# A change to a kernel

A Trainium2 kernel in Tile for eight cores. Each change is traced through the code before it is run; then its result is given, and at the end why.

## The inputs

From the reference program:

~~~python
kernel_name = 'mk_seq_preln_d1_jaxref_r4_102af7'
~~~

The reference program's inputs, by name, type and shape, before any split over the cores:

~~~text
L0_attn_x: bfloat16 [8, 512, 256]
L0_attn_qkv_w: bfloat16 [768, 256]
L0_attn_out_w: bfloat16 [256, 256]
L0_ffn_w1_w: bfloat16 [1024, 256]
L0_ffn_w1_s: bfloat16 [1024]
L0_ffn_w2_w: bfloat16 [1024, 256]
L0_ffn_w2_s: bfloat16 [1024]
L0_ffn_h1_w: bfloat16 [1024, 1024]
L0_ffn_h1_s: bfloat16 [1024]
L0_ffn_h2_w: bfloat16 [1024, 1024]
L0_ffn_h2_s: bfloat16 [1024]
L0_ffn_w3_w: bfloat16 [256, 1024]
L0_ffn_w3_s: bfloat16 [256]
~~~

## The kernel

This version passes the check below. Lines that stand in the diff are not repeated here, as marked.

~~~python
import numpy as np
import concourse.bass as bass
import concourse.tile as tile
# ... lines 4 to 9 stand in the diff
def input_shard_spec():
    return {
        "L0_attn_x": (ALL, None, None),
        "L0_ffn_w1_w": (ALL, None),
        "L0_ffn_w1_s": (ALL,),
        "L0_ffn_w2_w": (ALL, None),
        "L0_ffn_w2_s": (ALL,),
        "L0_ffn_h1_w": (ALL, None),
        "L0_ffn_h1_s": (ALL,),
        "L0_ffn_h2_w": (ALL, None),
        "L0_ffn_h2_s": (ALL,),
        "L0_ffn_w3_w": (None, ALL),
    }
def _constants():
    import ml_dtypes
    ident = np.eye(128, dtype=np.float32)
    perm = np.zeros((128, 256), np.float32)
    for h in range(8):
        for d in range(16):
            perm[16 * h + d, 32 * h + d] = 1.0
        for i in range(8):
            perm[16 * h + 2 * i + 1, 32 * h + 16 + 2 * i] = -1.0
            perm[16 * h + 2 * i, 32 * h + 16 + 2 * i + 1] = 1.0
    p = np.arange(128)
    jm = ((p[:, None] // 32 == p[None, :] // 32) & (p[:, None] % 16 == p[None, :] % 16)).astype(np.float32)
    diag = (p[:, None] <= p[None, :]).astype(np.float32)
    prev = (p[:, None] >= p[None, :]).astype(np.float32)
    prev0 = np.maximum(prev, (p[:, None] < 4).astype(np.float32))
    inv = (1.0 / np.float32(10000.0) ** (np.arange(0, 16, 2, dtype=np.float32) / np.float32(16))).astype(np.float32)
    ang = (np.arange(512, dtype=np.float32)[None, :] * inv[p % 8][:, None]).astype(np.float32)
    trig = np.where((p % 32 < 16)[:, None], np.cos(ang), np.sin(ang)).astype(np.float32)
    t, h = np.arange(4), np.arange(16)
    km = (4 * t[None, :, None] + p[:, None, None] // 32 == h[None, None, :]).astype(np.float32)
    km = np.repeat(km[..., None], 4, 3).reshape(128, 256)
# ... lines 44 to 50 stand in the diff
    out = outs[0]
    x = ins["L0_attn_x"]
    c1, c2 = _constants()
    c1_d = nc.inline_tensor(c1, name="const_first")
    c2_d = nc.inline_tensor(c2, name="const_second")
    groups = [list(range(8))]
    from contextlib import ExitStack
    with ExitStack() as es:
        sb = es.enter_context(tc.sbuf_pool(name="sb", bufs=1))
        wk = es.enter_context(tc.sbuf_pool(name="wk", bufs=2))
        pS = es.enter_context(tc.psum_pool(name="pS", bufs=2))
        pO = es.enter_context(tc.psum_pool(name="pO", bufs=2))
        pG = es.enter_context(tc.psum_pool(name="pG", bufs=2))
        def big(name):
            return pS.tile([128, 2, 512], F32, name=name, tag="s")
        def one(name, shape=(128, 512), dt=F32):
            return pG.tile(list(shape), dt, name=name, tag="g")
        def acc(name, shape=(128, 512), dt=F32):
            return pO.tile(list(shape), dt, name=name, tag="o")
# ... lines 70 to 141 stand in the diff
        hA = sb.tile([128, 8, 512], BF, name="hA")
        hB = sb.tile([128, 8, 512], BF, name="hB")
        hC = sb.tile([128, 8, 512], BF, name="hC")
        ob = sb.tile([128, 4, 256], BF, name="ob")
        send1 = sb.tile([128, 4, 128], BF, name="send1")
        send2 = sb.tile([128, 8, 128], BF, name="send2")
        send3 = sb.tile([128, 10, 128], BF, name="send3")
# ... lines 149 to 236 stand in the diff
            nc.tensor.matmul(ps[:], lhsT=sel, rhs=v1[:, 0, :, :].rearrange("p h d -> p (h d)"), start=True, stop=True)
            nc.vector.tensor_tensor(out=vg[:], in0=ps[:], in1=vmask, op=ALU.mult)
        def globals_p():
            ps = one("pg", (64, 256))
# ... lines 241 to 321 stand in the diff
                ps = big("ph")
                for j in range(2):
                    for kt in range(8):
                        nc.tensor.matmul(ps[:, j, 0:n], lhsT=ev[:, 2 * mp + j, kt, :], rhs=src[:, kt, tok], start=kt == 0, stop=kt == 7)
                nc.scalar.activation(out=dst[:, 2 * mp : 2 * mp + 2, tok], in_=ps[:, :, 0:n], func=ACT.Gelu)
        def last(hf):
            for t in (2 * hf, 2 * hf + 1):
                ps = one("pl", (128, 256))
                for kt in range(8):
# ... lines 331 to 353 stand in the diff
        layer(every3, hB, hC, slice(256, 512))
        last(1)
        allo = sb.tile([128, 8, 1024], BF, name="allo")
        with tc.collective(replica_groups=groups, shared_outs=[allo[:]], sems=1) as cc:
            inc = cc.remote_dma_broadcast_einops(allo[:], ob[:].rearrange("p a b -> p (a b)"), remote_sem=cc.sems[0], repeat="R p f -> S p R f")
            cc.wait_inc(cc.sems[0], inc, acquire=[allo[:]])
        for r in range(8):
            eng = nc.sync if r % 2 else nc.scalar
            eng.dma_start(out=out[r].rearrange("(t p) e -> p t e", p=128), in_=allo[:, r, :].rearrange("p (t e) -> p t e", t=4))
~~~

## The check

Each version is built for the chip and then run in the instruction-level simulator with its race detector on. The run must end, and the outputs must be finite and agree with the reference within bounds. A version can fail by a data race, a semaphore race, a deadlock, NaN or inf, wrong values, a read of memory that it has not written, or a refusal by the build. The simulator fills memory that was never written with NaN and refuses most reads of bytes that still belong to an earlier tile. Tile gives a tile its slot at its first write; tiles of one tag take their slots in the order in which the code first writes them, while other ready work may be reordered; a deadlock over slots is found when the kernel is built.

## Change 1, to the kernel above

~~~diff
--- before.py
+++ after.py
@@ -4,6 +4,8 @@
 from concourse import mybir
 BF = mybir.dt.bfloat16
 F32 = mybir.dt.float32
+I32 = mybir.dt.int32
+E = mybir.EngineType
 ACT = mybir.ActivationFunctionType
 ALU = mybir.AluOpType
 ALL = ("core_a", "core_b", "hbm")
@@ -44,7 +46,8 @@
     vm = np.repeat((p[:, None] // 4 == h[None, :]).astype(np.float32)[..., None], 17, 2).reshape(128, 272)
     sel = (p[:, None] == (np.arange(64) % 4)[None, :]).astype(np.float32)
     first = np.concatenate([ident, perm * 0.25, perm], 1)
-    second = np.concatenate([trig, jm, diag, prev0, diag, prev, diag, prev, diag, km, vm, sel], 1)
+    ones = np.ones((128, 128), np.float32)
+    second = np.concatenate([trig, jm, diag, prev0, diag, prev, diag, prev, diag, km, vm, sel, ones], 1)
     return first.astype(ml_dtypes.bfloat16), second.astype(ml_dtypes.bfloat16)
 def kernel(tc, ins, outs):
     nc = tc.nc
@@ -70,72 +73,59 @@
         k1 = sb.tile([128, 640], BF, name="k1")
         xt = sb.tile([128, 4, 256], BF, name="xt")
         wq = sb.tile([128, 6, 256], BF, name="wq")
-        k2 = sb.tile([128, c2.shape[1]], BF, name="k2")
+        k2 = sb.tile([128, 640], BF, name="k2")
+        k3 = sb.tile([128, c2.shape[1] - 640], BF, name="k3")
         w12 = sb.tile([128, 2, 256], BF, name="w12")
         h1n = sb.tile([128, 1024], BF, name="h1n")
         h2n = sb.tile([128, 1024], BF, name="h2n")
         w3n = sb.tile([128, 2, 128], BF, name="w3n")
-        scl = sb.tile([128, 6], BF, name="scl")
+        scl = sb.tile([128, 4], BF, name="scl")
+        scl3 = sb.tile([128, 2], BF, name="scl3")
         wo = sb.tile([128, 2, 256], BF, name="wo")
         xr = x[0].rearrange("(t p) e -> p t e", p=128)
         wqr = ins["L0_attn_qkv_w"].rearrange("(t p) e -> p t e", p=128)
         nc.sync.dma_start(out=xt[:, 0:2, :], in_=xr[:, 0:2, :])
         nc.scalar.dma_start(out=k1[:], in_=c1_d[:, :])
         nc.sync.dma_start(out=wq[:, 0:4, :], in_=wqr[:, 0:4, :])
-        nc.scalar.dma_start(out=k2[:, 0:640], in_=c2_d[:, 0:640])
+        nc.scalar.dma_start(out=k2[:], in_=c2_d[:, 0:640])
         nc.sync.dma_start(out=xt[:, 2:4, :], in_=xr[:, 2:4, :])
         nc.sync.dma_start(out=wq[:, 4:6, :], in_=wqr[:, 4:6, :])
+        for i, n in enumerate(["w1_s", "w2_s", "h1_s", "h2_s"]):
+            nc.gpsimd.dma_start(out=scl[:, i : i + 1], in_=ins["L0_ffn_" + n].rearrange("(p o) -> p o", o=1))
+        nc.sync.dma_start(out=k3[:], in_=c2_d[:, 640:])
         nc.sync.dma_start(out=w12[:, 0, :], in_=ins["L0_ffn_w1_w"][:, :])
         nc.sync.dma_start(out=w12[:, 1, :], in_=ins["L0_ffn_w2_w"][:, :])
-        nc.gpsimd.dma_start(out=h1n[:], in_=ins["L0_ffn_h1_w"][:, :])
-        for i, n in enumerate(["w1_s", "w2_s", "h1_s", "h2_s"]):
-            nc.gpsimd.dma_start(out=scl[:, i : i + 1], in_=ins["L0_ffn_" + n].rearrange("(p o) -> p o", o=1))
-        nc.sync.dma_start(out=k2[:, 640:], in_=c2_d[:, 640:])
+        nc.sync.dma_start(out=h1n[:], in_=ins["L0_ffn_h1_w"][:, :])
         nc.sync.dma_start(out=h2n[:], in_=ins["L0_ffn_h2_w"][:, :])
         nc.sync.dma_start(out=w3n[:], in_=ins["L0_ffn_w3_w"].rearrange("(t p) e -> p t e", p=128))
-        nc.sync.dma_start(out=scl[:, 4:6], in_=ins["L0_ffn_w3_s"].rearrange("(t p) -> p t", p=128))
+        nc.sync.dma_start(out=scl3[:], in_=ins["L0_ffn_w3_s"].rearrange("(t p) -> p t", p=128))
         nc.sync.dma_start(out=wo[:], in_=ins["L0_attn_out_w"].rearrange("(t p) e -> p t e", p=128))
         ident = k1[:, 0:128]
         perms = [k1[:, 128:384], k1[:, 384:640]]
         trig = k2[:, 0:512]
         jm = k2[:, 512:640]
-        maskA = k2[:, 640 : 640 + 384]
-        maskB = k2[:, 1024:1536]
-        kmask = k2[:, 1536:1792].rearrange("p (t h g) -> p t h g", t=4, h=16)
-        vmask = k2[0:64, 1792:2064]
-        sel = k2[:, 2064:2128]
+        maskA = k3[:, 0:384]
+        maskB = k3[:, 384:896]
+        kmask = k3[:, 896:1152].rearrange("p (t h g) -> p t h g", t=4, h=16)
+        vmask = k3[0:64, 1152:1424]
+        sel = k3[:, 1424:1488]
+        ones = k3[:, 1488:1616]
         halfc = sb.tile([128, 4], F32, name="halfc")
         nc.gpsimd.memset(halfc[:], -0.5)
-        def layernorm(src, dst, n):
-            st = wk.tile([128, n, 6], F32, name="st")
-            mv = wk.tile([128, n, 2], F32, name="mv")
-            rs = wk.tile([128, n], F32, name="rs")
-            for i in range(n):
-                nc.vector.bn_stats(out=st[:, i, :], in_=src(i))
-                nc.vector.bn_aggr(out=mv[:, i, :], in_=st[:, i, :])
-            nc.vector.tensor_scalar(out=rs[:], in0=mv[:, :, 1], scalar1=1e-5, scalar2=None, op0=ALU.add)
-            nc.gpsimd.tensor_tensor(out=rs[:], in0=rs[:], in1=halfc[:, 0:n], op=ALU.pow)
-            for i in range(n):
-                nc.vector.tensor_scalar(
-                    out=dst(i), in0=src(i), scalar1=mv[:, i, 0:1], scalar2=rs[:, i : i + 1],
-                    op0=ALU.subtract, op1=ALU.mult,
-                )
-        def transposes(ps, blocks):
-            for i, b in enumerate(blocks):
-                nc.tensor.transpose(ps[:, i, :], b, ident)
         wqT = sb.tile([128, 2, 2, 512], BF, name="wqT")
         wvT = sb.tile([128, 2, 256], BF, name="wvT")
         woT = sb.tile([128, 2, 256], BF, name="woT")
         xn = sb.tile([128, 4, 256], BF, name="xn")
-        xnT = sb.tile([128, 2, 512], BF, name="xnT")
+        xnT = [sb.tile([128, 2, 256], BF, name=f"xnT{i}") for i in range(2)]
         qT = sb.tile([128, 4, 512], BF, name="qT")
         kR = sb.tile([128, 4, 512], BF, name="kR")
         kT = sb.tile([128, 4, 512], BF, name="kT")
         v1 = sb.tile([128, 4, 16, 17], BF, name="v1")
-        nc.gpsimd.memset(v1[:, :, :, 16:17], 1.0)
         kg = sb.tile([128, 4, 16, 4], BF, name="kg")
         vg = sb.tile([64, 272], BF, name="vg")
         pgs = sb.tile([64, 256], BF, name="pgs")
+        on = sb.tile([128, 4, 256], BF, name="on")
+        rc = sb.tile([128, 4, 16], F32, name="rc")
         x2 = sb.tile([128, 4, 256], F32, name="x2")
         xn2 = sb.tile([128, 4, 256], BF, name="xn2")
         xn2T = sb.tile([128, 2, 512], BF, name="xn2T")
@@ -149,88 +139,122 @@
         every1 = sb.tile([128, 8, 4, 128], BF, name="every1")
         every2 = sb.tile([128, 8, 8, 128], BF, name="every2")
         every3 = sb.tile([128, 8, 10, 128], BF, name="every3")
-        sclf = sb.tile([128, 6], F32, name="sclf")
-        def attn_weights():
-            for qk in range(2):
-                ps = big("pw")
-                for kt in range(2):
-                    for fb in range(2):
-                        nc.tensor.matmul(
-                            ps[:, kt, fb * 256 : fb * 256 + 256], lhsT=wq[:, 2 * qk + fb, kt * 128 : kt * 128 + 128],
-                            rhs=perms[qk], start=True, stop=True,
-                        )
-                for kt in range(2):
-                    if qk == 0:
-                        nc.scalar.copy(out=wqT[:, qk, kt, :], in_=ps[:, kt, :])
-                    else:
-                        nc.vector.tensor_copy(out=wqT[:, qk, kt, :], in_=ps[:, kt, :])
+        sclf = sb.tile([128, 4], F32, name="sclf")
+        sclf3 = sb.tile([128, 2], F32, name="sclf3")
+        def stats(src, n, tag):
+            st = wk.tile([128, n, 6], F32, name="st", tag="st" + tag)
+            mv = wk.tile([128, n, 2], F32, name="mv", tag="mv" + tag)
+            rs = wk.tile([128, n], F32, name="rs", tag="rs" + tag)
+            for i in range(n):
+                nc.vector.bn_stats(out=st[:, i, :], in_=src(i))
+            for i in range(n):
+                nc.vector.bn_aggr(out=mv[:, i, :], in_=st[:, i, :])
+            nc.vector.tensor_scalar(out=rs[:], in0=mv[:, :, 1], scalar1=1e-5, scalar2=None, op0=ALU.add)
+            nc.gpsimd.tensor_tensor(out=rs[:], in0=rs[:], in1=halfc[:, 0:n], op=ALU.pow)
+            return mv, rs
+        def normalize(src, dst, mv, rs, n):
+            for i in range(n):
+                nc.vector.tensor_scalar(
+                    out=dst(i), in0=src(i), scalar1=mv[:, i, 0:1], scalar2=rs[:, i : i + 1],
+                    op0=ALU.subtract, op1=ALU.mult,
+                )
+        def transposes(ps, blocks):
+            for i, b in enumerate(blocks):
+                nc.tensor.transpose(ps[:, i, :], b, ident)
+        def qk_weights(qk):
+            ps = big("pw")
+            for kt in range(2):
+                for fb in range(2):
+                    nc.tensor.matmul(
+                        ps[:, kt, fb * 256 : fb * 256 + 256], lhsT=wq[:, 2 * qk + fb, kt * 128 : kt * 128 + 128],
+                        rhs=perms[qk], start=True, stop=True,
+                    )
+            return ps
+        def v_weights():
             ps = one("pwv", (128, 4, 128), BF)
             transposes(ps, [wq[:, 4 + fb, kt * 128 : kt * 128 + 128] for kt in range(2) for fb in range(2)])
             nc.scalar.copy(out=wvT[:].rearrange("p k (f c) -> p (k f) c", c=128), in_=ps[:])
-        def qkv_in(hf):
+        def x_transpose(hf):
             t0 = 2 * hf
-            tok = slice(256 * hf, 256 * hf + 256)
-            layernorm(lambda i: xt[:, t0 + i, :], lambda i: xn[:, t0 + i, :], 2)
             ps = one("pxT", (128, 4, 128), BF)
             transposes(ps, [xn[:, t0 + t, k * 128 : k * 128 + 128] for k in range(2) for t in range(2)])
-            nc.vector.tensor_copy(out=xnT[:, :, tok], in_=ps[:].rearrange("p (k t) c -> p k (t c)", k=2))
-        def qkv(hf):
+            nc.vector.tensor_copy(out=xnT[hf][:], in_=ps[:].rearrange("p (k t) c -> p k (t c)", k=2))
+        def rope(hf, qk, tp, ps):
+            tok = slice(256 * hf, 256 * hf + 256)
+            dst = kR if qk else qT
+            for j in range(2):
+                for kt in range(2):
+                    c = (2 * tp + j) * 128
+                    nc.tensor.matmul(ps[:, j, :], lhsT=wqT[:, qk, kt, c : c + 128], rhs=xnT[hf][:, kt, :],
+                                     start=kt == 0, stop=kt == 1)
+            nc.vector.tensor_tensor(out=dst[:, 2 * tp : 2 * tp + 2, tok], in0=ps,
+                                    in1=trig[:, tok].unsqueeze(1).to_broadcast([128, 2, 256]), op=ALU.mult)
+        def pair_sum(hf, tp):
+            tok = slice(256 * hf, 256 * hf + 256)
+            ps = one("pk", (128, 2, 256))
+            for j in range(2):
+                nc.tensor.matmul(ps[:, j, :], lhsT=jm, rhs=kR[:, 2 * tp + j, tok], start=True, stop=True)
+            nc.scalar.copy(out=kT[:, 2 * tp : 2 * tp + 2, tok], in_=ps[:])
+        def values(hf):
             t0 = 2 * hf
-            tok = slice(256 * hf, 256 * hf + 256)
-            trb = trig[:, tok].unsqueeze(1).to_broadcast([128, 2, 256])
-            for qk, dst in ((1, kR), (0, qT)):
-                ps = big("pqk")
-                pv = ps[:].rearrange("p a (j c) -> p a j c", j=2)
-                for tp in range(2):
-                    for j in range(2):
-                        for kt in range(2):
-                            c = (2 * tp + j) * 128
-                            nc.tensor.matmul(pv[:, tp, j, :], lhsT=wqT[:, qk, kt, c : c + 128], rhs=xnT[:, kt, tok],
-                                             start=kt == 0, stop=kt == 1)
-                    nc.vector.tensor_tensor(out=dst[:, 2 * tp : 2 * tp + 2, tok], in0=pv[:, tp, :, :], in1=trb, op=ALU.mult)
-            for tp in range(2):
-                ps = one("pk", (128, 2, 256))
-                for j in range(2):
-                    nc.tensor.matmul(ps[:, j, :], lhsT=jm, rhs=kR[:, 2 * tp + j, tok], start=True, stop=True)
-                nc.scalar.copy(out=kT[:, 2 * tp : 2 * tp + 2, tok], in_=ps[:])
             ps = one("pv", (128, 2, 256))
             for t in range(2):
                 for kt in range(2):
-                    nc.tensor.matmul(ps[:, t, :], lhsT=xnT[:, kt, (t0 + t) * 128 : (t0 + t) * 128 + 128], rhs=wvT[:, kt, :],
+                    nc.tensor.matmul(ps[:, t, :], lhsT=xnT[hf][:, kt, t * 128 : t * 128 + 128], rhs=wvT[:, kt, :],
                                      start=kt == 0, stop=kt == 1)
             nc.scalar.copy(out=v1[:, t0 : t0 + 2, :, 0:16], in_=ps[:].rearrange("p t (h d) -> p t h d", d=16))
-        def ffn_weights():
-            nc.vector.tensor_copy(out=sclf[:], in_=scl[:])
-            nc.vector.tensor_scalar(out=sclf[:, 1:2], in0=sclf[:, 1:2], scalar1=0.5, scalar2=None, op0=ALU.mult)
-            for i in range(2):
-                nc.vector.tensor_scalar(out=w12[:, i, :], in0=w12[:, i, :], scalar1=sclf[:, i : i + 1], scalar2=None, op0=ALU.mult)
-            nc.vector.tensor_scalar(out=h1n[:], in0=h1n[:], scalar1=sclf[:, 2:3], scalar2=None, op0=ALU.mult)
-            nc.vector.tensor_scalar(out=h2n[:], in0=h2n[:], scalar1=sclf[:, 3:4], scalar2=None, op0=ALU.mult)
-            for i in range(2):
-                nc.vector.tensor_scalar(out=w3n[:, i, :], in0=w3n[:, i, :], scalar1=sclf[:, 4 + i : 5 + i], scalar2=None, op0=ALU.mult)
-            ps = acc("pw1", (128, 4, 128), BF)
-            transposes(ps, [w12[:, i, k * 128 : k * 128 + 128] for i in range(2) for k in range(2)])
-            nc.scalar.copy(out=send1[:], in_=ps[:])
-            ps = acc("ph1", (128, 8, 128), BF)
-            transposes(ps, [h1n[:, k * 128 : k * 128 + 128] for k in range(8)])
-            nc.vector.tensor_copy(out=send2[:], in_=ps[:])
-            ps = acc("ph2", (128, 8, 128), BF)
-            transposes(ps, [h2n[:, k * 128 : k * 128 + 128] for k in range(8)])
-            nc.scalar.copy(out=send3[:, 0:8, :], in_=ps[:])
-            ps = acc("pw3", (128, 2, 128), BF)
-            transposes(ps, [w3n[:, i, :] for i in range(2)])
-            nc.vector.tensor_copy(out=send3[:, 8:10, :], in_=ps[:])
-            with tc.collective(replica_groups=groups, shared_outs=[every1[:], every2[:], every3[:]], sems=3) as cc:
-                incs = []
-                for i, (e, s) in enumerate([(every1, send1), (every2, send2), (every3, send3)]):
-                    incs.append(cc.remote_dma_broadcast_einops(
-                        e[:].rearrange("p r a b -> p r (a b)"), s[:].rearrange("p a b -> p (a b)"),
-                        remote_sem=cc.sems[i], repeat="R p f -> S p R f"))
-                for i, e in enumerate([every1, every2, every3]):
-                    cc.wait_inc(cc.sems[i], incs[i], acquire=[e[:]])
-            ps = acc("pwo", (128, 4, 128), BF)
-            transposes(ps, [wo[:, fb, kt * 128 : kt * 128 + 128] for kt in range(2) for fb in range(2)])
-            nc.scalar.copy(out=woT[:].rearrange("p k (f c) -> p (k f) c", c=128), in_=ps[:])
+        def shard_blocks(blocks, dst, eng):
+            ps = one("pwt", (128, len(blocks), 128), BF)
+            transposes(ps, blocks)
+            if eng is nc.scalar:
+                nc.scalar.copy(out=dst, in_=ps[:])
+            else:
+                eng.tensor_copy(out=dst, in_=ps[:])
+        def scale(dst, s, eng):
+            eng.tensor_scalar(out=dst, in0=dst, scalar1=s, scalar2=None, op0=ALU.mult)
+        S, P, O = {}, {}, {}
+        def scores(i):
+            hf, pi = divmod(i, 8)
+            hq, pr = divmod(pi, 2)
+            ps = S[i] = big("sc")
+            for a in range(2):
+                r = 2 * pr + a
+                kap = kT[32 * r : 32 * r + 32, hq, :]
+                qap = qT[32 * r : 32 * r + 32, hq, :]
+                s = ps[:, a, :]
+                if hf == 0:
+                    nc.tensor.matmul(s[:, 0:256], lhsT=kap[:, 0:128], rhs=qap[:, 0:256], start=True, stop=True)
+                    nc.tensor.matmul(s[:, 256:384], lhsT=kap[:, 128:256], rhs=qap[:, 128:256], start=True, stop=True)
+                else:
+                    nc.tensor.matmul(s[:, 0:128], lhsT=kap[:, 128:256], rhs=qap[:, 256:384], start=True, stop=True)
+                    nc.tensor.matmul(s[:, 128:384], lhsT=kap[:, 256:384], rhs=qap[:, 256:512], start=True, stop=True)
+                    nc.tensor.matmul(s[:, 384:512], lhsT=kap[:, 384:512], rhs=qap[:, 384:512], start=True, stop=True)
+        def exps(i):
+            n = 384 if i < 8 else 512
+            P[i] = wk.tile([128, 2, 512], BF, name="pT", tag="pT", bufs=5)
+            nc.scalar.activation(out=P[i][:, :, 0:n], in_=S[i][:, :, 0:n], func=ACT.Exp)
+        def mask(i, eng):
+            n = 384 if i < 8 else 512
+            m = maskA if i < 8 else maskB
+            eng.tensor_tensor(out=P[i][:, :, 0:n], in0=P[i][:, :, 0:n],
+                              in1=m.unsqueeze(1).to_broadcast([128, 2, n]), op=ALU.mult)
+        def weighted(i):
+            hf, pi = divmod(i, 8)
+            if pi == 0:
+                O[hf] = [acc(f"o{t}", (128, 16, 17)) for t in range(2)]
+                if hf == 1:
+                    for t in range(2):
+                        nc.tensor.matmul(O[1][t][:].rearrange("p h d -> p (h d)"), lhsT=pgs[:, 128 * t : 128 * t + 128],
+                                         rhs=vg[:], start=True, stop=False, skip_group_check=True)
+            if hf == 0:
+                uses = [(0, 0, 0, True, True), (1, 0, 1, True, False), (1, 1, 2, False, True)]
+            else:
+                uses = [(0, 1, 0, False, False), (0, 2, 1, False, True), (1, 2, 2, False, False), (1, 3, 3, False, True)]
+            for a in range(2):
+                h = 2 * pi + a
+                for t, kc, blk, st, sp in uses:
+                    nc.tensor.matmul(O[hf][t][:, h, :], lhsT=P[i][:, a, blk * 128 : blk * 128 + 128], rhs=v1[:, kc, h, :],
+                                     start=st, stop=sp, skip_group_check=True)
         def globals_kv():
             nc.vector.tensor_tensor(out=kg[:], in0=kT[:, :, 0:4].unsqueeze(2).to_broadcast([128, 4, 16, 4]), in1=kmask, op=ALU.mult)
             ps = one("pvg", (64, 272))
@@ -241,81 +265,57 @@
             for t in range(4):
                 nc.tensor.matmul(ps[:], lhsT=kg[:, t, :, :].rearrange("p h g -> p (h g)"), rhs=qT[:, t, 256:512], start=t == 0, stop=t == 3)
             nc.scalar.activation(out=pgs[:], in_=ps[:], func=ACT.Exp)
-        def attention(hf):
-            nb = 3 if hf == 0 else 4
-            mask = maskA if hf == 0 else maskB
-            o = [acc(f"o{t}", (128, 16, 17)) for t in range(2)]
-            if hf == 1:
-                for t in range(2):
-                    nc.tensor.matmul(o[t][:].rearrange("p h d -> p (h d)"), lhsT=pgs[:, 128 * t : 128 * t + 128],
-                                     rhs=vg[:], start=True, stop=False, skip_group_check=True)
-            for hq in range(4):
-                for pr in range(2):
-                    ps = big("sc")
-                    for a in range(2):
-                        r = 2 * pr + a
-                        rows = slice(32 * r, 32 * r + 32)
-                        kap = kT[rows, hq, :]
-                        qap = qT[rows, hq, :]
-                        s = ps[:, a, :]
-                        if hf == 0:
-                            nc.tensor.matmul(s[:, 0:256], lhsT=kap[:, 0:128], rhs=qap[:, 0:256], start=True, stop=True)
-                            nc.tensor.matmul(s[:, 256:384], lhsT=kap[:, 128:256], rhs=qap[:, 128:256], start=True, stop=True)
-                        else:
-                            nc.tensor.matmul(s[:, 0:128], lhsT=kap[:, 128:256], rhs=qap[:, 256:384], start=True, stop=True)
-                            nc.tensor.matmul(s[:, 128:384], lhsT=kap[:, 256:384], rhs=qap[:, 256:512], start=True, stop=True)
-                            nc.tensor.matmul(s[:, 384:512], lhsT=kap[:, 384:512], rhs=qap[:, 384:512], start=True, stop=True)
-                    pt = wk.tile([128, 2, 512], BF, name="pT", tag="pT", bufs=4)
-                    nc.scalar.activation(out=pt[:, :, 0 : nb * 128], in_=ps[:, :, 0 : nb * 128], func=ACT.Exp)
-                    eng = nc.vector if (2 * hq + pr) % 4 != 2 else nc.gpsimd
-                    eng.tensor_tensor(out=pt[:, :, 0 : nb * 128], in0=pt[:, :, 0 : nb * 128],
-                                      in1=mask.unsqueeze(1).to_broadcast([128, 2, nb * 128]), op=ALU.mult)
-                    if hf == 0:
-                        uses = [(0, 0, 0, True, True), (1, 0, 1, True, False), (1, 1, 2, False, True)]
-                    else:
-                        uses = [(0, 1, 0, False, False), (0, 2, 1, False, True), (1, 2, 2, False, False), (1, 3, 3, False, True)]
-                    for a in range(2):
-                        h = 4 * hq + 2 * pr + a
-                        for t, kc, blk, st, sp in uses:
-                            nc.tensor.matmul(o[t][:, h, :], lhsT=pt[:, a, blk * 128 : blk * 128 + 128], rhs=v1[:, kc, h, :],
-                                             start=st, stop=sp, skip_group_check=True)
-            on = wk.tile([128, 2, 256], BF, name="on")
-            rc = wk.tile([128, 2, 16], F32, name="rc")
+        def divide(hf):
             for t in range(2):
-                nc.vector.reciprocal(out=rc[:, t, :], in_=o[t][:, :, 16])
+                g = 2 * hf + t
+                nc.vector.reciprocal(out=rc[:, g, :], in_=O[hf][t][:, :, 16])
                 nc.vector.tensor_tensor(
-                    out=on[:, t, :].rearrange("p (h d) -> p h d", d=16), in0=o[t][:, :, 0:16],
-                    in1=rc[:, t, :].unsqueeze(2).to_broadcast([128, 16, 16]), op=ALU.mult)
-            return on
-        def post(hf, on):
+                    out=on[:, g, :].rearrange("p (h d) -> p h d", d=16), in0=O[hf][t][:, :, 0:16],
+                    in1=rc[:, g, :].unsqueeze(2).to_broadcast([128, 16, 16]), op=ALU.mult)
+        oT = [sb.tile([128, 2, 2, 128], BF, name=f"oT{i}") for i in range(2)]
+        LN2 = {}
+        def post_a(hf):
+            ps = one("poT", (128, 4, 128), BF)
+            transposes(ps, [on[:, 2 * hf + t, k * 128 : k * 128 + 128] for t in range(2) for k in range(2)])
+            nc.vector.tensor_copy(out=oT[hf][:].rearrange("p t k c -> p (t k) c"), in_=ps[:])
+        def post_b(hf):
             t0 = 2 * hf
-            oT = wk.tile([128, 2, 2, 128], BF, name="oT")
-            ps = one("poT", (128, 4, 128), BF)
-            transposes(ps, [on[:, t, k * 128 : k * 128 + 128] for t in range(2) for k in range(2)])
-            nc.vector.tensor_copy(out=oT[:].rearrange("p t k c -> p (t k) c"), in_=ps[:])
             ps = one("py", (128, 2, 256))
             for t in range(2):
                 for k in range(2):
-                    nc.tensor.matmul(ps[:, t, :], lhsT=oT[:, t, k, :], rhs=woT[:, k, :], start=k == 0, stop=k == 1)
+                    nc.tensor.matmul(ps[:, t, :], lhsT=oT[hf][:, t, k, :], rhs=woT[:, k, :], start=k == 0, stop=k == 1)
             nc.vector.tensor_tensor(out=x2[:, t0 : t0 + 2, :], in0=ps[:], in1=xt[:, t0 : t0 + 2, :], op=ALU.add)
-            layernorm(lambda i: x2[:, t0 + i, :], lambda i: xn2[:, t0 + i, :], 2)
+            LN2[hf] = stats(lambda i: x2[:, t0 + i, :], 2, "p")
+        def post_c(hf):
+            t0 = 2 * hf
+            normalize(lambda i: x2[:, t0 + i, :], lambda i: xn2[:, t0 + i, :], *LN2[hf], 2)
+        def post_d(hf):
+            t0 = 2 * hf
             ps = one("px2", (128, 4, 128), BF)
             transposes(ps, [xn2[:, t0 + t, k * 128 : k * 128 + 128] for k in range(2) for t in range(2)])
             nc.scalar.copy(out=xn2T[:, :, 256 * hf : 256 * hf + 256], in_=ps[:].rearrange("p (k t) c -> p k (t c)", k=2))
-        def stage1(hf, alloc):
+        ZG = {}
+        def gate_mm(hf, mp, alloc):
             tok = slice(256 * hf, 256 * hf + 256)
-            for mp in range(4):
-                z, g = alloc("z"), alloc("gg")
-                for dst, which in ((z, 0), (g, 1)):
-                    for j in range(2):
-                        for kt in range(2):
-                            nc.tensor.matmul(dst[:, j, :], lhsT=every1[:, 2 * mp + j, 2 * which + kt, :], rhs=xn2T[:, kt, tok],
-                                             start=kt == 0, stop=kt == 1)
-                th = wk.tile([128, 2, 256], BF, name="th")
-                u = wk.tile([128, 2, 256], F32, name="u")
-                nc.scalar.activation(out=th[:], in_=z, func=ACT.Tanh, scale=0.5)
-                nc.vector.scalar_tensor_tensor(out=u[:], in0=th[:], scalar=1.0, in1=z, op0=ALU.add, op1=ALU.mult)
-                nc.vector.tensor_tensor(out=hA[:, 2 * mp : 2 * mp + 2, tok], in0=u[:], in1=g, op=ALU.mult)
+            z, g = ZG[hf, mp] = alloc()
+            for dst, which in ((z, 0), (g, 1)):
+                for j in range(2):
+                    for kt in range(2):
+                        nc.tensor.matmul(dst[:, j, :], lhsT=every1[:, 2 * mp + j, 2 * which + kt, :], rhs=xn2T[:, kt, tok],
+                                         start=kt == 0, stop=kt == 1)
+        def gate(hf, mp):
+            tok = slice(256 * hf, 256 * hf + 256)
+            z, g = ZG[hf, mp]
+            th = wk.tile([128, 2, 256], BF, name="th")
+            u = wk.tile([128, 2, 256], F32, name="u")
+            nc.scalar.activation(out=th[:], in_=z, func=ACT.Tanh, scale=0.5)
+            nc.vector.scalar_tensor_tensor(out=u[:], in0=th[:], scalar=1.0, in1=z, op0=ALU.add, op1=ALU.mult)
+            nc.vector.tensor_tensor(out=hA[:, 2 * mp : 2 * mp + 2, tok], in0=u[:], in1=g, op=ALU.mult)
+        def small_zg():
+            return [one(n, (128, 2, 256))[:] for n in ("z", "gg")]
+        def big_zg():
+            t = big("zg")
+            return [t[:, i, :].rearrange("p (a b) -> p a b", a=2) for i in range(2)]
         def layer(ev, src, dst, tok):
             n = tok.stop - tok.start
             for mp in range(4):
@@ -331,23 +331,163 @@
                     nc.tensor.matmul(ps[:], lhsT=hC[:, kt, 128 * t : 128 * t + 128],
                                      rhs=every3[:, kt, 8:10, :].rearrange("p a b -> p (a b)"), start=kt == 0, stop=kt == 7)
                 nc.vector.tensor_tensor(out=ob[:, t, :], in0=ps[:], in1=x2[:, t, :], op=ALU.add)
-        qkv_in(0)
-        attn_weights()
-        qkv(0)
-        qkv_in(1)
-        qkv(1)
-        globals_kv()
-        ffn_weights()
-        on = attention(0)
-        globals_p()
-        post(0, on)
-        stage1(0, lambda n: one(n, (128, 2, 256))[:])
-        on = attention(1)
-        post(1, on)
-        def from_big(n):
-            t = big(n)
-            return t[:, 0, :].rearrange("p (a b) -> p a b", a=2)
-        stage1(1, from_big)
+        def check_sums():
+            cnt = sb.tile([128, 1], I32, name="cnt")
+            le = wk.tile([128, 64], F32, name="le")
+            ok = wk.tile([128, 64], BF, name="ok")
+            r = rc[:].rearrange("p t h -> p (t h)")
+            nc.vector.tensor_scalar(out=le[:], in0=r, scalar1=1e24, scalar2=None, op0=ALU.is_le)
+            nc.vector.scalar_tensor_tensor(out=ok[:], in0=r, scalar=1e-24, in1=le[:], op0=ALU.is_ge, op1=ALU.mult)
+            ps = one("pc", (128, 64))
+            nc.tensor.matmul(ps[:], lhsT=ones, rhs=ok[:], start=True, stop=True)
+            with nc.allow_low_precision("counts up to 8192"):
+                nc.vector.tensor_reduce(out=cnt[:], in_=ps[:], op=ALU.add, axis=mybir.AxisListType.X)
+            return nc.values_load(cnt[0:1, 0:1], min_val=0, max_val=8192)
+        def redo():
+            with tc.For_i(0, 4, 1) as i:
+                kS = wk.tile([128, 512], BF, name="kS", bufs=1)
+                qS = wk.tile([128, 512], BF, name="qS", bufs=1)
+                vS = wk.tile([128, 4, 68], BF, name="vS", bufs=1)
+                oS = wk.tile([128, 4, 64], BF, name="oS", bufs=1)
+                nc.vector.tensor_copy(out=kS[:].unsqueeze(1), in_=kT[:, bass.ds(i, 1), :])
+                nc.vector.tensor_copy(out=qS[:].unsqueeze(1), in_=qT[:, bass.ds(i, 1), :])
+                nc.vector.tensor_copy(out=vS[:], in_=v1[:].rearrange("p t h d -> p t (h d)")[:, :, bass.ds(i * 68, 68)])
+                for r in range(4):
+                    rows = slice(32 * r, 32 * r + 32)
+                    for t in range(4):
+                        n = 128 * (t + 1)
+                        sp = big("sq")
+                        nc.tensor.matmul(sp[:, 0, 0:n], lhsT=qS[rows, 128 * t : 128 * t + 128], rhs=kS[rows, 0:n], start=True, stop=True)
+                        sm = wk.tile([128, 512], F32, name="sm")
+                        nc.vector.tensor_copy(out=sm[:, 0:n], in_=sp[:, 0, 0:n])
+                        nc.gpsimd.affine_select(out=sm[:, 0:n], in_=sm[:, 0:n], compare_op=ALU.is_ge, fill=-1e30,
+                                                base=128 * t, channel_multiplier=1, pattern=[[-1, n]])
+                        if t:
+                            nc.gpsimd.affine_select(out=sm[:, 4:n], in_=sm[:, 4:n], compare_op=ALU.is_ge, fill=-1e30,
+                                                    base=4 - 128 * t + 128, channel_multiplier=-1, pattern=[[1, n - 4]])
+                        mx = wk.tile([128, 1], F32, name="mx")
+                        nc.vector.tensor_reduce(out=mx[:], in_=sm[:, 0:n], op=ALU.max, axis=mybir.AxisListType.X)
+                        nc.vector.tensor_scalar(out=mx[:], in0=mx[:], scalar1=-1.0, scalar2=None, op0=ALU.mult)
+                        pb = wk.tile([128, 512], BF, name="pb")
+                        nc.scalar.activation(out=pb[:, 0:n], in_=sm[:, 0:n], func=ACT.Exp, bias=mx[:], scale=1.0)
+                        tp = one("pbT", (128, 4, 128), BF)
+                        transposes(tp, [pb[:, 128 * c : 128 * c + 128] for c in range(t + 1)])
+                        pq = wk.tile([128, 4, 128], BF, name="pq")
+                        nc.vector.tensor_copy(out=pq[:, 0 : t + 1, :], in_=tp[:, 0 : t + 1, :])
+                        op = acc("op", (128, 17))
+                        for c in range(t + 1):
+                            nc.tensor.matmul(op[:], lhsT=pq[:, c, :], rhs=vS[:, c, 17 * r : 17 * r + 17], start=c == 0, stop=c == t)
+                        iv = wk.tile([128, 1], F32, name="iv")
+                        nc.vector.reciprocal(out=iv[:], in_=op[:, 16:17])
+                        nc.vector.tensor_scalar(out=oS[:, t, 16 * r : 16 * r + 16], in0=op[:, 0:16], scalar1=iv[:], scalar2=None, op0=ALU.mult)
+                nc.vector.tensor_copy(out=on[:, :, bass.ds(i * 64, 64)], in_=oS[:])
+            for hf in range(2):
+                post_a(hf)
+                post_b(hf)
+                post_c(hf)
+                post_d(hf)
+            for mp in range(4):
+                gate_mm(0, mp, small_zg)
+                gate(0, mp)
+        order = es.enter_context(tc.manual_schedule(engines={E.PE, E.Activation, E.DVE, E.Pool}))
+        ln = stats(lambda i: xt[:, i, :], 2, "a")
+        nc.gpsimd.memset(v1[:, :, :, 16:17], 1.0)
+        pk = qk_weights(1)
+        nc.scalar.copy(out=wqT[:, 1, 0, :], in_=pk[:, 0, :])
+        nc.scalar.copy(out=wqT[:, 1, 1, :], in_=pk[:, 1, :])
+        ln_b = stats(lambda i: xt[:, 2 + i, :], 2, "b")
+        normalize(lambda i: xt[:, i, :], lambda i: xn[:, i, :], *ln, 2)
+        x_transpose(0)
+        pq_ = qk_weights(0)
+        nc.scalar.copy(out=wqT[:, 0, 0, :], in_=pq_[:, 0, :])
+        nc.vector.tensor_copy(out=wqT[:, 0, 1, :], in_=pq_[:, 1, :])
+        kb, qb = big("pqk"), big("pqk")
+        kb = kb[:].rearrange("p a (j c) -> p a j c", j=2)
+        qb = qb[:].rearrange("p a (j c) -> p a j c", j=2)
+        rope(0, 1, 0, kb[:, 0])
+        rope(0, 0, 0, qb[:, 0])
+        pair_sum(0, 0)
+        rope(0, 1, 1, kb[:, 1])
+        rope(0, 0, 1, qb[:, 1])
+        v_weights()
+        pair_sum(0, 1)
+        normalize(lambda i: xt[:, 2 + i, :], lambda i: xn[:, 2 + i, :], *ln_b, 2)
+        values(0)
+        def prep_scales():
+            nc.vector.tensor_copy(out=sclf[:], in_=scl[:])
+            nc.vector.tensor_scalar(out=sclf[:, 1:2], in0=sclf[:, 1:2], scalar1=0.5, scalar2=None, op0=ALU.mult)
+            nc.vector.tensor_copy(out=sclf3[:], in_=scl3[:])
+            for i in range(2):
+                scale(w12[:, i, :], sclf[:, i : i + 1], nc.vector)
+        def send_12():
+            shard_blocks([w12[:, i, k * 128 : k * 128 + 128] for i in range(2) for k in range(2)], send1[:], nc.scalar)
+        def pool_scales():
+            scale(h1n[:], sclf[:, 2:3], nc.gpsimd)
+            for i in range(2):
+                scale(w3n[:, i, :], sclf3[:, i : i + 1], nc.gpsimd)
+            scale(h2n[:], sclf[:, 3:4], nc.gpsimd)
+        def gate_all(hf, mp, alloc):
+            gate_mm(hf, mp, alloc)
+            gate(hf, mp)
+        def open_sends():
+            with tc.collective(replica_groups=groups, shared_outs=[every1[:], every2[:], every3[:]], sems=3) as cc:
+                incs = []
+                for i, (e, s) in enumerate([(every1, send1), (every2, send2), (every3, send3)]):
+                    incs.append(cc.remote_dma_broadcast_einops(
+                        e[:].rearrange("p r a b -> p r (a b)"), s[:].rearrange("p a b -> p (a b)"),
+                        remote_sem=cc.sems[i], repeat="R p f -> S p R f"))
+                for i, e in enumerate([every1, every2, every3]):
+                    cc.wait_inc(cc.sems[i], incs[i], acquire=[e[:]])
+        fill = {
+            0: [prep_scales, lambda: x_transpose(1)],
+            1: [lambda: rope(1, 1, 0, one("pr", (128, 2, 256))[:]), pool_scales],
+            2: [lambda: rope(1, 0, 0, one("pr", (128, 2, 256))[:]), lambda: pair_sum(1, 0)],
+            3: [lambda: rope(1, 1, 1, one("pr", (128, 2, 256))[:]), send_12],
+            4: [lambda: rope(1, 0, 1, one("pr", (128, 2, 256))[:]), lambda: pair_sum(1, 1)],
+            5: [lambda: values(1), globals_kv],
+            6: [lambda: shard_blocks([h1n[:, k * 128 : k * 128 + 128] for k in range(8)], send2[:], nc.vector), globals_p],
+            7: [lambda: shard_blocks([h2n[:, k * 128 : k * 128 + 128] for k in range(8)], send3[:, 0:8, :], nc.scalar)],
+            8: [lambda: shard_blocks([w3n[:, i, :] for i in range(2)], send3[:, 8:10, :], nc.vector), open_sends,
+                lambda: shard_blocks([wo[:, fb, kt * 128 : kt * 128 + 128] for kt in range(2) for fb in range(2)],
+                                     woT[:].rearrange("p k (f c) -> p (k f) c", c=128), nc.scalar)],
+            9: [lambda: post_a(0)],
+            10: [lambda: post_b(0)],
+            11: [lambda: post_c(0), lambda: post_d(0)],
+            13: [lambda: gate_all(0, 0, small_zg)],
+            15: [lambda: gate_all(0, 1, small_zg)],
+        }
+        on_pool = {10, 13}
+        scores(0)
+        exps(0)
+        scores(1)
+        exps(1)
+        for i in range(16):
+            if i + 2 < 16:
+                scores(i + 2)
+            mask(i, nc.gpsimd if i in on_pool else nc.vector)
+            if i + 2 < 16:
+                exps(i + 2)
+            if i == 8:
+                divide(0)
+            for f in fill.get(i, []):
+                f()
+            if i >= 1:
+                weighted(i - 1)
+        weighted(15)
+        divide(1)
+        post_a(1)
+        gate_mm(0, 2, big_zg)
+        post_b(1)
+        gate(0, 2)
+        safe = check_sums()
+        post_c(1)
+        gate_mm(0, 3, big_zg)
+        post_d(1)
+        gate(0, 3)
+        with tc.If(safe != 8192):
+            redo()
+        for mp in range(4):
+            gate_all(1, mp, big_zg)
         layer(every2, hA, hB, slice(0, 512))
         layer(every3, hB, hC, slice(0, 256))
         last(0)
~~~

### Trace

1. Hunks in order.
 - Imports add `I32` and `E`.
 - `_constants` appends `ones` to `second` (128 more columns).
 - Tile `k2` splits into `k2` (640 columns) and `k3`. `scl` splits into `scl` (4) and `scl3` (2). The loads move queues.
 - `xnT` becomes two tiles, `on` and `rc` become `sb` tiles over 4 token blocks, and `sclf` splits.
 - `layernorm` splits into `stats` and `normalize`. `attn_weights`, `qkv` and `ffn_weights` become small functions that use `one` (tag g) where `acc` (tag o) or `big` (tag s) stood.
 - `attention` becomes `scores`, `exps`, `mask`, `weighted` and `divide`. `post` becomes `post_a` to `post_d`. `stage1` becomes `gate_mm` and `gate`.
 - New are `check_sums`, `redo`, `manual_schedule` for PE, Activation, DVE and Pool, the `fill` table and `tc.If(safe != 8192)`.

2. Constants. `second` holds trig 512, jm 128, then diag, prev0 and diag 384, four masks 512, km 256, vm 272, sel 64, ones 128: 2256 columns. `k3` is 2256 - 640 = 1616 wide. maskA is 0:384, maskB 384:896, kmask 896:1152, vmask 1152:1424, sel 1424:1488, ones 1488:1616. Each matches and `c2_d[:, 640:]` fills all of it.

3. PSUM sizes. A tile of tag s is 2*512*4 = 4096 bytes, two banks, times 2 slots = 4 banks. Tags o and g take 2 banks each. The total is 8, all that the Trainium skill's PSUM page gives. `pwt` with eight bf16 blocks is 2048 bytes, one bank.

4. Can the fixed order deadlock on tag s? Order: `pk`, `pq_`, `kb`, `qb`, S[0], S[1], and so on. `kb` needs `pk`'s slot, whose two scalar copies come earlier. `qb` needs `pq_`, whose copies come earlier. S[0] follows both ropes of `kb`. At i=0 `scores(2)` takes S[0]'s slot, read only by `exps(0)` before the loop. At i=13 `scores(15)` takes S[13]'s, read by `exps(13)` at i=11. `gate_mm(0, 2, big_zg)` takes S[14]'s, already read. Every earlier tile's last use precedes the new first write.

5. Tag g and pT. At i=2 `rope` ends its `pr` tile before `pair_sum` opens `pk`. At i=13 `z` and `gg` are written and consumed by `gate` before another g tile opens. For pT, `exps(i + 2)` reuses the slot of P[i-3], last read by `weighted(i - 3)` at iteration i-2. Five slots suffice.

6. Are half 1's inputs ready? `scores(8)` is issued at i=6. The last `rope(1, 0, 1)` and `pair_sum(1, 1)` are at i=4. `values(1)` and `globals_kv` are at i=5, `globals_p` at i=6, and `weighted(8)` runs at i=9. `send3`'s last blocks come at i=8 just before `open_sends`, and `every1` is first read at i=13. All written before they are read.

7. Score banks. `s = ps[:, a, :]` gives row tiles r and r+1 a bank each, so the two row tiles of one tile never share a bank. A reused bank is first read by `exps`, which the slot release waits for.

8. Does `divide(0)` follow all its writers? The loop ends with `if i >= 1: weighted(i - 1)`, while `if i == 8: divide(0)` stands before the fills and before that line. Trips:
 - i=0: no `weighted`.
 - i=1: `weighted(0)` opens O[0] and writes heads 0 and 1.
 - i=4: `weighted(3)` writes heads 6 and 7.
 - i=7: `weighted(6)`, pi=6, `h = 2 * pi + a`, heads 12 and 13.
 - i=8: `divide(0)` first, and only then `weighted(7)`, heads 14 and 15.
 So when `divide(0)` is issued, heads 14 and 15 of both O[0] tiles have no writer yet.

9. What does it read? `nc.vector.reciprocal(out=rc[:, g, :], in_=O[hf][t][:, :, 16])` reads all sixteen heads, and the multiply reads `O[hf][t][:, :, 0:16]`. Heads 14 and 15 are fp32 columns 238 to 271 of each bank. Could an earlier tile have written them? `acc` is called before this only for O[0]: `ffn_weights`' use of `acc` is removed and `shard_blocks` uses `one`. The columns are therefore virgin memory. Could a matmul fill its whole bank? Each writes 17 columns, and `start=True` clears bits, not data, as the Trainium skill's PSUM page states.

10. Could a dependency pull `weighted(7)` forward? Dependencies come from traced order. The matmul traced after the read becomes a write-after-read and waits behind `divide(0)`, and the manual schedule holds the engines to the written order. The read comes first on every schedule.

11. Does the later path repair it? `rc` is NaN for those heads, `is_le` and `is_ge` on NaN give 0, so `cnt` falls short of 8192 and `redo()` rewrites `on`, both posts and half 0's gates. The outputs might therefore end finite. That does not undo the earlier read: the simulator has already read unwritten PSUM, and NaN has gone through `on`, `post_a(0)`, `x2` and the layer norm. In half 1, `divide(1)` follows `weighted(15)` and is complete.

12. Remaining places. In `redo`, `kS`, `qS` and `vS` are written before use. `pb` columns 0:n and `tp[:, 0 : t + 1, :]` are bounded by what was written. GpSimd's `affine_select` and `scale` act on SBUF only. `ones` times `ok` sums 64 columns over 128 partitions, at most 8192, which fits `max_val`.

13. Forecast. The slot, layout and fill order close. One fault is certain on every schedule: `divide(0)` at i == 8 reads heads 14 and 15 before `weighted(7)` writes them, in columns nothing has touched. The first event is a read of never-written PSUM, and the NaN in `rc` and `on` is its consequence. The guarded redo might hide it from the outputs, which leaves a small chance of passing. The NaN label is the nearest alternative.

Verdict before the run: it reads memory that it has not written, or goes out of bounds (chance of passing: 7 in 100).

### Result

The version read memory that it had not written, or went out of bounds.

~~~text
concourse.bass_interp.WorkerFailure: Worker process crashed during simulation: 1 (exit code 1), 2 (exit code 1), 3 (exit code 1), 4 (exit code 1), 5 (exit code 1), 6 (exit code 1), 7 (exit code 1), 8 (exit code 1)
Worker 1 raised RuntimeError: Attempt to read data for psum tensor o0_311 (id: 16) accessed memory that's partially uninitialized
(The other workers' errors are in this exception's `raised`, and on stderr.)
~~~

## Trying a fix

Steps 8 and 9 found this fault: worker 1's partially uninitialized psum tensor o0_311 is the t=0 tile of O[0], read by divide(0) before weighted(7) fills heads 14 and 15. The repair must put divide(0) after weighted(7) and before post_a(0) at i=9.

~~~diff
--- before.py
+++ after.py
@@ -468,10 +468,10 @@
             if i + 2 < 16:
                 exps(i + 2)
-            if i == 8:
-                divide(0)
             for f in fill.get(i, []):
                 f()
             if i >= 1:
                 weighted(i - 1)
+            if i == 8:
+                divide(0)
         weighted(15)
         divide(1)
~~~

All sixteen heads of O[0] are written when divide(0) reads them, and it still stands before post_a(0) and before weighted(8) opens the next two tiles of tag o. No tile or byte is added, and every wait points backwards in the written order. The main risk is a fault that the early stop hid, in the gates, the count that feeds tc.If, or redo under the manual schedule. Chance of passing: 82 in 100.

The patched version passed the check.

The patched version passed; it was not run on a chip. `divide(0)` now follows `weighted(7)` and still precedes `post_a(0)` at i=9, so the patch cures the fault. At i=8 it gives up the early place of `divide(0)` on the Vector engine, which now comes after that trip's fills; no part of the change is lost. The head of trip 9, before its fills, would serve as well.

## Why change 1 failed

The deciding rule comes from the code and the check: Tile orders a read only after writes traced before it, and the simulator refuses most reads of unwritten bytes, this one by `nc.vector.reciprocal` included. Before the change, `attention(hf)` finished its loops over `hq` and `pr` before it issued the reciprocal, so the whole accumulator always had its writers.

On a chip the read would return whatever PSUM held, since the Trainium skill's PSUM page says that data persists across kernels. Half 0's last two heads would then be wrong, and `check_sums` tests only the range of `rc`, so plausible leftovers would not trigger `redo()`.

The trace in hindsight. Steps 8 to 10 decided it and hold. The error at the read settles the doubt left in step 11 whether `redo()` might hide the fault. Step 11 says "the simulator has already read unwritten PSUM, and NaN has gone through `on`"; in fact the simulator refused that read, so no NaN travelled on in this run. Step 13 repeats the slip with "the NaN in `rc` and `on` is its consequence". Step 1 is too wide in two places, without bearing on the fault: of the loads only `h1n`'s changes queue, and `qk_weights` and half 0's ropes keep `big`. The trace named no second fault, and the pass of the patched version showed none.

To carry over. When a loop is software-pipelined by hand, write out the iteration in which a consumer of the whole accumulator runs and check that the last producer call is issued before it, not later in the same iteration.
